# A change to a kernel

A Trainium2 kernel in Tile. Each change is traced through the code before it is run; then its result is given, and at the end why.

## The inputs

From the reference program:

~~~python
kernel_name = 'mk_conv_attn_hybrid_d4_conv_nchw96_1eb0de'
~~~

The reference program's inputs, by name, type and shape:

~~~text
x: float32 [4, 96, 64, 64]
L0_conv_in_norm_g: float32 [96]
L0_conv_in_norm_b: float32 [96]
L0_conv_in_proj_w: float32 [384, 96]
L0_conv_conv_w: float32 [192, 1, 3, 3]
L0_conv_conv_b: float32 [192]
L0_conv_x_proj_w: float32 [4, 38, 192]
L0_conv_dt_w: float32 [4, 192, 6]
L0_conv_dt_b: float32 [4, 192]
L0_conv_A_logs: float32 [768, 16]
L0_conv_Ds: float32 [768]
L0_conv_out_norm_g: float32 [192]
L0_conv_out_norm_b: float32 [192]
L0_conv_out_proj_w: float32 [96, 192]
L1_conv_weight: float32 [96, 96, 3, 3]
L1_conv_bias: float32 [96]
L1_conv_offset_w: float32 [18, 96, 3, 3]
L1_conv_offset_b: float32 [18]
L1_conv_mask_w: float32 [9, 96, 3, 3]
L1_conv_mask_b: float32 [9]
L2_attn_w1: float32 [192, 96]
L2_attn_bn1_gamma: float32 [192]
L2_attn_bn1_beta: float32 [192]
L2_attn_bn1_mean: float32 [192]
L2_attn_bn1_var: float32 [192]
L2_attn_r: float32 [192, 192]
L2_attn_i: float32 [192, 192]
L2_attn_rb: float32 [192]
L2_attn_ib: float32 [192]
L2_attn_w2: float32 [96, 192]
L2_attn_bn2_gamma: float32 [96]
L2_attn_bn2_beta: float32 [96]
L2_attn_bn2_mean: float32 [96]
L2_attn_bn2_var: float32 [96]
L2_ffn_W1: float32 [384, 96]
L2_ffn_b1: float32 [384]
L2_ffn_W2: float32 [96, 384]
L2_ffn_b2: float32 [96]
L3_attn_Wqkv: float32 [96, 288]
L3_attn_bqkv: float32 [288]
L3_attn_Wff: float32 [96, 96]
L3_attn_bff: float32 [96]
L3_ffn_W1: float32 [384, 96]
L3_ffn_b1: float32 [384]
L3_ffn_W2: float32 [96, 384]
L3_ffn_b2: float32 [96]
~~~

## The kernel

This version passes the check below. Parts that the changes do not touch are left out, as marked.

~~~python
from contextlib import ExitStack
import numpy as np
import concourse.bass as bass
import concourse.tile as tile
from concourse import mybir
F32 = mybir.dt.float32
F16 = mybir.dt.float16
BF16 = mybir.dt.bfloat16
F8 = mybir.dt.float8e5
I32 = mybir.dt.int32
U32 = mybir.dt.uint32
AF = mybir.ActivationFunctionType
ALU = mybir.AluOpType
PSUM = bass.MemoryType.PSUM
DRAM = bass.MemoryType.DRAM
B, C, H, W = 4, 96, 64, 64
# ... lines 17 to 19 left out
T = 1024
NT = L // T
CH = 512
NCH = L // CH
# ... lines 24 to 33 left out
def prepare(x, **w):
# ... lines 35 to 86 left out
    om = np.concatenate([ow[0::2], ow[1::2], w["L1_conv_mask_w"].reshape(9, C, 9)])
# ... lines 88 to 136 left out
class Step:
    def __init__(self, work, wait=0.0, holds=0, new=False, takes="", frees=""):
        self.work, self.wait, self.holds, self.new = work, wait, holds, new
        self.takes, self.frees = takes.split(), frees.split()
def cost(pe=0.0, dve=0.0, act=0.0, pool=0.0, **more):
    return Step((pe, dve, act, pool), **more)
def wait(us=0.0, **more):
    return Step((0.0,) * 4, us, **more)
NOTHING = wait()
BLOCKED = object()
PE, DVE, ACT, POOL = range(4)
# ... lines 148 to 151 left out
class Clock:
    def __init__(self):
        self.ends = [0.0] * 4
        self.own = 0.0
# ... lines 156 to 158 left out
    def now(self):
        return max(self.ends[DVE], self.due) if self.own is None else self.own
# ... lines 161 to 163 left out
    def has_room(self, work, ready):
        now = self.now()
        idle = self.idle if self.own is None else self.own
        if self.own is None and work[DVE] and self.beside >= BESIDE:
            return False
        first = next((e for e in (PE, ACT, DVE, POOL) if work[e]), None)
        if ready > (now if first is None else max(self.ends[first], idle)):
            return False
        return all(not w or e <= now + a for w, e, a in zip(work, self.ends, AHEAD))
    def precede(self, work):
        if self.enter and work[DVE] and self.own is None and self.entered + MARGIN <= self.ends[DVE]:
            self.enter()
    def add(self, engine, us, ready):
        self.ends[engine] = max(self.ends[engine], ready) + us
        return self.ends[engine]
    def queue(self, step, ready):
        end = ready
        for engine in (PE, ACT):
            if step.work[engine]:
                end = self.add(engine, step.work[engine], end)
        ends = [end]
        for engine in (DVE, POOL):
            if step.work[engine]:
                ends.append(self.add(engine, step.work[engine], end))
        self.beside += step.work[DVE]
        return max(ends) + step.wait
class Chain:
    def __init__(self, steps, ready):
        self.steps, self.ready = steps, ready
        self.done, self.holds, self.new, self.takes = 0, 0, True, []
        self.kind = steps.gi_code
def pipe(net, chains, width, every=0, lane=None, **tiles):
    chains, active = iter(chains), []
    clock, known, more = net.clock, net.known, True
    end, free = clock.now(), tiles
    while True:
        if more and len(active) < width:
            steps = next(chains, None)
# ... lines 202 to 208 left out
        for n, chain in enumerate(active):
            if chain.new and not net.has_bank(1 + (n > 0 and not active[0].holds)):
                continue
            if any(
                a.done <= chain.done + every
                for a in active[:n]
                if lane is None or (a.kind is lane) == (chain.kind is lane)
            ):
                continue
            if not all(free.get(tag, net.arrived.get(tag, 0)) > 0 for tag in chain.takes):
# ... lines 219 to 224 left out
        for tag in chain.takes:
# ... lines 226 to 234 left out
        for tag in step.frees:
# ... lines 236 to 240 left out
        chain.holds, chain.new, chain.takes = step.holds, step.new, step.takes
        yield None
    yield wait(max(0.0, end - clock.now()))
# ... lines 244 to 247 left out
class Stream:
    def __init__(self, net, work, own=False):
        self.net, self.work, self.ready, self.over, self.piped = net, work, 0.0, False, False
        self.held, self.own = 0, own
    def step(self):
        net = self.net
        net.stream = self
# ... lines 255 to 270 left out
class Net:
    def __init__(self, ctx, tc, ins):
        self.tc, self.nc, self.ins = tc, tc.nc, ins
        nc = self.nc
        self.const = ctx.enter_context(tc.tile_pool(name="const", bufs=1))
        self.dram = ctx.enter_context(tc.tile_pool(name="scratch", bufs=1, space=DRAM))
        self.psum = ctx.enter_context(tc.tile_pool(name="mm", bufs=3, space=PSUM))
# ... lines 278 to 280 left out
        for n in (C, DI):
            t = self.to_row[n] = self.const.tile([128, 65], F32, name=f"to_row{n}")
            nc.vector.memset(t, 0.0)
            nc.vector.memset(t[:, 1:2], 1.0 / n)
        self.eps = self.const.tile([128, 1], F32, name="eps")
        nc.vector.memset(self.eps, 1e-5)
        self.one = self.const.tile([128, 1], F32, name="one")
        nc.vector.memset(self.one, 1.0)
        self.exp_and_log()
        self.sampled = set()
# ... lines 291 to 297 stand in the diff
        self.nc.sync.dma_start(t, src)
        return t
# ... lines 300 to 310 stand in the diff
    def exp_and_log(self):
        self.nc.scalar.preload_act_table_set("natural_log_exp_and_others")
    def in_program_order(self):
        last = {}
        why = mybir.DependencyInfo(mybir.DependencyClass.NoSync, mybir.DependencyReason.DATA)
        for ins in list(self.nc.cur_bb.bb.instructions):
            if not ins.is_executable:
                continue
            if ins.engine in last:
                self.tc.add_manual_dep(ins, last[ins.engine], why, reason="program order")
            last[ins.engine] = ins.name
    def inv_sqrt_steps(self, out, var, tmp, p):
        nc, eps = self.nc, self.eps[:p]
        nc.scalar.activation(out, var, AF.Ln, bias=eps)
        nc.scalar.activation(out, out, AF.Exp, scale=-0.5)
        nc.scalar.activation(tmp, out, AF.Square)
        yield cost(act=1.9)
        nc.vector.scalar_tensor_tensor(tmp, var, eps, tmp, ALU.add, ALU.mult)
        nc.vector.tensor_scalar(tmp, tmp, -0.5, 1.5, ALU.mult, ALU.add)
        nc.vector.tensor_mul(out, out, tmp)
        yield cost(dve=2.2)
# ... lines 332 to 334 left out
    def group_norm_stats(self, x, pool, key, stats, st=None):
        nc = self.nc
        if st is None:
            st = pool.tile([C, NCH, 6], F32, name=f"gnst{key}", tag="gnst")
            for j in range(NCH):
                nc.vector.bn_stats(st[:, j, :], x[:, j * CH : (j + 1) * CH])
# ... lines 341 to 343 left out
        nc.vector.bn_aggr(mv, st)
        yield cost(dve=0.4)
        self.hold(1)
        gm = self.mm(f"gnps{key}", C)
        nc.tensor.matmul(gm[:, 0:1], lhsT=self.grp3, rhs=mv[:, 0:1], start=True, stop=True)
        yield cost(pe=0.3)
# ... lines 350 to 353 left out
        nc.vector.scalar_tensor_tensor(dv[:, 1:2], dv[:, 0:1], dv[:, 0:1], mv[:, 1:2], ALU.mult, ALU.add)
        self.hold(-1)
        yield cost(dve=1.6)
        self.hold(1)
        gv = self.mm(f"gnpv{key}", C)
        nc.tensor.matmul(gv[:, 0:1], lhsT=self.grp3, rhs=dv[:, 1:2], start=True, stop=True)
        yield cost(pe=0.3)
# ... lines 361 to 363 left out
    def centred(self, x, cen, dst, key, pool, bias=None, groups=(0, 1), arriving=False):
        nc = self.nc
        var = self.mm(f"lnv{key}")
        self.hold(1)
        sqs = {}
        def chain(j):
            yield wait(new=True, takes=f"sq x{j}" if arriving else "sq")
            cs = slice(j * CH, (j + 1) * CH)
            pc = self.mm(f"lnc{key}_{j}")
# ... lines 373 to 379 left out
            else:
                nc.scalar.activation(sq, pc, AF.Square, bias=bias)
                nc.scalar.activation(d, view(pc), AF.Identity, bias=bias)
            yield cost(pe=1.1, act=1.2, frees=f"v{j // 4}")
        def sums(r):
            yield wait(takes=f"v{r}")
# ... lines 386 to 393 left out
            yield cost(pe=1.3, frees="sq sq sq sq")
        def chains():
            for r in groups:
                for q in range(4):
                    yield chain(4 * r + q)
                yield sums(r)
        yield from pipe(self, chains(), 5, every=-99, sq=4, v0=-3, v1=-3)
# ... lines 401 to 405 left out
    def spread(self, rstd, j, n, key):
        pb = self.mm(f"lnb{key}_{j}")
        row = self.ident[:, j : j + 1].to_broadcast([128, 128])
# ... lines 409 to 412 left out
class Unit:
    def __init__(self, b, k, step, g, i, q):
# ... lines 415 to 420 left out
        self.key = f"{b}_{k}_{self.j}_{g}_{self.s}"
        self.first_of_block = i == 0 and q == 0
        self.first_of_step = self.first_of_block and g == 0
        self.ts = slice(self.j * T, (self.j + 1) * T)
# ... lines 425 to 427 left out
class Layer0:
    def __init__(self, ctx, net, x1):
        self.net, self.x1 = net, x1
        tc, nc, ins = net.tc, net.nc, net.ins
        wp = ctx.enter_context(tc.tile_pool(name="l0w", bufs=1))
# ... lines 433 to 445 left out
        with tc.tile_pool(name="l0prep", bufs=1) as tp:
# ... lines 447 to 450 left out
            nc.vector.tensor_mul(cw, cw, w_in[:, :256].unsqueeze(1).to_broadcast([C, 9, 256]))
            nc.sync.dma_start(self.wc_d, cw)
        dram = net.dram
        self.u_d = [dram.tile([DI, L], F32, name=f"u{b}") for b in range(B)]
        self.z_d = [dram.tile([DI, L], F32, name=f"z{b}") for b in range(B)]
        self.de_d = [dram.tile([KG, DI, L], F32, name=f"de{b}") for b in range(B)]
        self.du_d = [dram.tile([KG, NCH, DI // 32, 3 * 32, CH], BF16, name=f"du{b}") for b in range(B)]
        self.bc_d = [dram.tile([KG, 2 * NS, L], F32, name=f"bcd{b}") for b in range(B)]
        self.y_d = [dram.tile([KG, DI, L], F32, name=f"y{b}") for b in range(B)]
        self.sp = ctx.enter_context(tc.tile_pool(name="l0s", bufs=2))
# ... lines 461 to 465 left out
    def first(self):
        net = self.net
        tc, nc = net.tc, net.nc
        b = 0
        with tc.tile_pool(name=f"l0u{b}", bufs=1) as up, tc.tile_pool(name=f"l0b{b}", bufs=1) as sm:
# ... lines 471 to 475 left out
            with tc.tile_pool(name=f"l0a{b}", bufs=1) as big, tc.tile_pool(name=f"l0i{b}", bufs=1) as cp:
                pad = big.tile([C, PW, PW], F32, name=f"pad{b}", tag="pad")
                weights = self.conv_weights(b, cp)
# ... lines 479 to 498 left out
    def before(self, b):
        net = self.net
        tc, nc, ins = net.tc, net.nc, net.ins
        with tc.tile_pool(name=f"l0u{b}", bufs=1) as up:
            us = []
            yield from self.inputs(b, up, us)
            with tc.tile_pool(name=f"l0b{b}", bufs=1) as sm:
                xp_a, xp_c = (net.load(q, sm) for q in ("xp_a", "xp_c"))
                dtw = net.load("dtw", sm)
                yield wait(4.0)
                xdbl = {}
                def chains():
                    yield self.projected(b, 0, us, xp_a, xp_c, sm, xdbl, (1, 0))
                    for j in range(NCH):
                        for ks in ((1,), (0, 1), (3,), (2, 3), (0,), (2,)):
                            yield self.steps(b, ks, j, us, dtw, sm, xdbl)
                        if j + 1 < NCH:
                            yield self.projected(b, j + 1, us, xp_a, xp_c, sm, xdbl, (1, 0))
# ... lines 517 to 530 left out
    def inputs(self, b, up, us):
        tc = self.net.tc
        x = self.tokens(b, up, us)
        with tc.tile_pool(name=f"l0a{b}", bufs=1) as big:
            pad = big.tile([C, PW, PW], F32, name=f"pad{b}", tag="pad")
            yield from self.normed_rows(b, x, pad)
            with tc.tile_pool(name=f"l0i{b}", bufs=1) as sm:
                weights = self.conv_weights(b, sm)
                yield wait(4.0)
# ... lines 540 to 543 left out
    def normed_rows(self, b, x, pad):
        net, rows, as_rows = self.net, self.rows, self.as_rows
        tc, nc = net.tc, net.nc
        with tc.tile_pool(name=f"l0n{b}", bufs=2) as sm:
            for edge in (pad[:, 0, :], pad[:, PW - 1, :], pad[:, :, 0], pad[:, :, PW - 1]):
                nc.gpsimd.memset(edge, 0.0)
            yield wait(4.0)
# ... lines 551 to 580 left out
    def conv(self, b, j, pad, us, weights, sm):
        net, rows, as_rows = self.net, self.rows, self.as_rows
# ... lines 583 to 621 left out
        yield cost(pe=2.0, act=3.8)
# ... lines 623 to 626 left out
        yield wait(frees=f"zt c{j}")
    def projected(self, b, j, us, xp_a, xp_c, sm, xdbl, qs, takes=""):
        net = self.net
        nc = net.nc
        cs = slice(j * CH, (j + 1) * CH)
        if takes:
            yield wait(new=True, takes=takes)
# ... lines 634 to 648 left out
    def steps(self, b, ks, j, us, dtw, sm, xdbl):
        net = self.net
# ... lines 651 to 656 left out
        yield wait(new=True, takes="ex lw")
# ... lines 658 to 663 left out
        nc.scalar.activation(ex, ex, AF.Exp, scale=-1.0)
        lw, w1 = tile_of("lw", 2), tile_of("w1", 2)
        nc.scalar.activation(lw, ex, AF.Ln, bias=net.one)
        nc.scalar.activation(w1, ex, AF.Identity, bias=net.one)
        yield cost(pe=2.2 if both else 1.1, act=2.7, holds=1, takes="rl")
        nc.vector.scalar_tensor_tensor(w1, w1, -1.0, ex, ALU.add, ALU.subtract)
        yield cost(dve=0.7, holds=1)
        nc.gpsimd.tensor_sub(lw, lw, w1)
        yield cost(pool=1.3, holds=1)
        nc.vector.scalar_tensor_tensor(pd, pd, 0.0, lw, ALU.max, ALU.add)
        if both and ks[0] % 2 == ks[1] % 2:
            q, xc = ks[0] % 2, us[2]
            own, far = slice(64 * q, 64 * q + 64), slice(64 - 64 * q, 128 - 64 * q)
# ... lines 677 to 691 left out
        yield cost(dve=1.4, holds=1, frees="lw")
        rl = tile_of("rl", 2)
        nc.scalar.copy(rl, pd)
        yield cost(act=0.6)
# ... lines 696 to 698 left out
        yield wait(takes="du", frees="rl")
        du = sm.tile([128, 3, CH], BF16, name=f"du{tk}", tag="du", bufs=2)
        nc.scalar.copy(du[:, 0, :], ex)
        yield cost(act=0.6, new=True)
# ... lines 703 to 706 left out
        yield cost(pe=1.5, act=0.6, holds=1, frees="ex")
# ... lines 708 to 711 left out
        yield cost(pe=0.4, act=0.6)
# ... lines 713 to 717 left out
        yield wait(frees="du")
# ... lines 719 to 777 left out
    def fetch(self, u, before):
# ... lines 779 to 787 left out
            u.state = sp.tile([128, DI // D8], F32, name=f"st{u.key}", tag="st")
# ... lines 789 to 796 left out
        if u.i == 1 and u.s == 1 and (k == 0 or u.back):
            add = u.sums["add"] = sp.tile([128, CH], F32, name=f"ad{u.key}", tag="ad", bufs=1)
# ... lines 799 to 805 left out
    def ring(self, name, n, dtype=F32):
        return self.sp.tile([128, T], dtype, name=name, tag="da", bufs=12)[:, :n]
# ... lines 808 to 824 left out
        self.net.nc.scalar.activation(u.da, u.da, AF.Exp, scale=self.al[:, a : a + 1])
# ... lines 826 to 842 left out
    def recur(self, u, free):
# ... lines 844 to 846 left out
        first = 0.0 if u.step == 0 else u.state[:, u.n : u.n + 1]
# ... lines 848 to 850 left out
    def weigh(self, u):
        if u.step < NT - 1:
            last = 0 if u.back else T - 1
# ... lines 854 to 861 left out
            py = u.sums["py"] = self.ps.tile([128, CH], F32, name=f"py{u.key}", tag="py")
# ... lines 863 to 866 left out
                    nc.tensor.matmul(py[qs], lhsT=m[:, qs], rhs=u.sums["add"], start=True, stop=False)
        py = u.sums["py"]
# ... lines 869 to 878 left out
    def settle(self, u):
        u.sums["yb"] = self.sp.tile([128, CH], F32, name=f"yb{u.key}", tag="yb", bufs=1)
# ... lines 881 to 890 left out
    def behind(self, b, x1=None, st=None):
        net = self.net
        tc, nc, ins = net.tc, net.nc, net.ins
        HB = 2
        while not all((b, 3, j) in self.summed for j in range(NT)):
            yield BLOCKED
        with (
            tc.tile_pool(name=f"l0o{b}", bufs=1, side="right") as big,
            tc.tile_pool(name=f"l0c{b}", bufs=2, side="right") as op,
        ):
# ... lines 901 to 903 left out
            for j0 in range(NCH - HB, -1, -HB):
                rows = H // 2 if x1 is None else H // 4
                if (j0 + HB) * NR % rows == 0:
# ... lines 907 to 913 left out
                    yield wait(4.0)
                while not all((b, 2, j * CH // T) in self.summed for j in range(j0, j0 + HB)):
                    yield BLOCKED
                ends = b == B - 1 and j0 == 0
# ... lines 918 to 920 left out
                var = net.mm(f"va{b}_{j0}")
                key = f"o{b}_{j0}"
                def centred(i):
# ... lines 924 to 930 left out
                    yield wait(5.0)
# ... lines 932 to 934 left out
                    yield cost(pool=3.1 * (not ends), dve=1.4 * ends, new=True)
                    for g, (o, c0, n) in enumerate(((ca, 0, 128), (cc, 128, D2))):
                        pc = net.mm(f"pc{g}{b}_{j}")
# ... lines 938 to 953 left out
                        yield cost(pe=1.1, new=True)
                yield from pipe(self.net, (centred(i) for i in range(HB)), 2)
# ... lines 956 to 962 left out
                def gated(i):
# ... lines 964 to 975 left out
                    for o, n, z, vg, vb in parts:
                        o = o[:, i, :]
                        nc.scalar.activation(o, o, AF.Identity, scale=net.vec(vg, n), bias=net.vec(vb, n))
# ... lines 979 to 986 left out
                    yield cost(pool=2.6 * (not ends), dve=1.4 * ends, new=True)
                    po = net.mm(f"po{b}_{j}")
# ... lines 989 to 997 left out
                    else:
                        nc.vector.bn_stats(st[:, j, :], xr)
                        yield cost(dve=1.4)
                yield from pipe(self.net, (gated(i) for i in range(HB)), 2)
def plain_rows(x, j):
    return x[:, j * CH : (j + 1) * CH].rearrange("p (h w) -> p h w", w=W)
class Layer1:
    def __init__(self, ctx, net, x1, x2):
        self.net, self.x1, self.x2 = net, x1, x2
# ... lines 1007 to 1009 left out
    def cleared(self):
        tc, nc = self.net.tc, self.net.nc
        with tc.tile_pool(name="l1z", bufs=1, side="right") as zp:
# ... lines 1013 to 1015 left out
            for v in self.views:
                for lo in (0, GW - 2):
                    nc.sync.dma_start(v[lo : lo + 2].rearrange("y x d -> x y d"), zero)
                    yield wait(6.0)
                    nc.sync.dma_start(v[:, lo : lo + 2], zero)
                    yield wait(6.0)
    def image(self, b, l0, ctx):
        net = self.net
        tc, nc = net.tc, net.nc
        last = b == B - 1
        if not last:
            yield from l0.behind(b)
        with ExitStack() as own:
            if last:
                kept = ctx.enter_context(tc.tile_pool(name=f"l1x{b}", bufs=1, side="right"))
                x = kept.tile([C, L], F32, name=f"x1_{b}", tag="x")
                st = kept.tile([C, NCH, 6], F32, name=f"gnst1_{b}", tag="gnst")
                yield from l0.behind(b, x, st)
            ix = own.enter_context(tc.tile_pool(name=f"l1i{b}", bufs=1, side="right"))
            idx = ix.tile([128, 288], U32, name=f"idx{b}", tag="idx")
            wt = ix.tile([128, 288, 4], F32, name=f"wt{b}", tag="wt")
            if last:
                slot = l0.wide(f"om{b}")
# ... lines 1039 to 1049 stand in the diff
                        ("over", one, 576, 288),
                        ("fr", two, 0, 288),
                        ("mask", two, 288, 144),
                        ("my0", two, 432, 144),
                        ("my1", two, 576, 144),
                        ("ind", two, 720, 144),
                    ):
                        parts[name] = tile[:, at : at + n]
                    parts["whole"] = l0.ring(f"whole{key}", 288, I32)
                    parts["rest"] = parts["over"]
                    yield from self.positions(key, lambda name, *_: parts[name], om, base, idx, wt, 16 * h, 16)
                    if h:
                        net.arrived["half"] = 1
                yield from self.offsets(b, x, st, om, place_of, l0)
            else:
                x = None
                with tc.tile_pool(name=f"l1o{b}", bufs=1, side="right") as keep:
                    om = keep.tile([128, 32, 27], F32, name=f"om{b}", tag="om")
                    yield from self.offsets(b, None, None, om, None, l0)
                    with tc.tile_pool(name=f"l1p{b}", bufs=1, side="right") as pp:
                        base = net.load("base", pp)
                        yield wait(4.0)
# ... lines 1072 to 1074 left out
                        yield from self.positions(f"{b}", arr, om, base, idx, wt, 0, 32)
            net.sampling_last = b == B - 1
            if b == B - 1:
                net.last_image = x
            yield from self.sample(b, x, idx, wt, l0, place_of if last else None)
        net.sampled.add(b)
    def offsets(self, b, x, st, om, place_of, l0):
        net = self.net
        tc, nc = net.tc, net.nc
        deep, pair = 1 if place_of is None else 4, [None]
        with tc.tile_pool(name=f"l1a{b}", bufs=1, side="right") as pre:
# ... lines 1086 to 1092 left out
            yield wait(3.0)
            stats = []
            yield from net.group_norm_stats(x, pre, f"1_{b}", stats, st)
            mean, rstd = stats
            nmr = pre.tile([C, 1], F32, name=f"nmr{b}", tag="nmr")
            nc.vector.scalar_tensor_tensor(nmr, mean, -1.0, rstd, ALU.mult, ALU.mult)
            yield cost(dve=0.2)
            v = self.views[b % 2]
            def filled(j):
                nc.scalar.activation(Layer0.rows(pad, j), plain_rows(x, j), AF.Identity, scale=rstd, bias=nmr)
                yield cost(act=0.8)
            yield from pipe(net, (filled(j) for j in range(NCH)), 2)
            def table(jj):
                yield wait(new=True, takes="pix")
                if place_of is None:
                    pix = pre.tile([128, 8, C], F32, name=f"pix{b}_{jj}", tag="pix")
                else:
                    pix = l0.ring(f"pix{b}_{jj}", 8 * C).rearrange("p (q c) -> p q c", c=C)
                for h in range(2):
                    pt = net.mm(f"pt{b}_{jj}_{h}")[:, : 4 * C].rearrange("p (q c) -> p q c", c=C)
# ... lines 1113 to 1123 left out
                    yield cost(pe=0.9, act=0.5, new=h == 0)
# ... lines 1125 to 1130 left out
                yield wait(frees="pix")
            def chunk(j):
                r0 = j * NR
                yield wait(new=True, takes="po")
                po = net.mm(f"po{b}_{j}")
# ... lines 1136 to 1147 left out
                yield cost(pe=0.8, holds=1, takes="oc")
                if place_of is None:
                    oc = pre.tile([128, CH], F32, name=f"oc{b}_{j}", tag="oc")
                else:
                    if j % 2 == 0:
                        pair[0] = l0.ring(f"oc{b}_{j}", 2 * CH)
                    oc = pair[0][:, j % 2 * CH : (j % 2 + 1) * CH]
                nc.scalar.activation(oc, po, AF.Identity, bias=net.vec(V_OMB))
                yield cost(act=0.7, new=True, frees="po")
                pm = net.mm(f"pm{b}_{j}")[:, : 4 * 27].rearrange("p (q c) -> p q c", c=27)
                for q in range(4):
                    nc.tensor.matmul(
                        pm[:, q, :], lhsT=oc[:, 128 * q : 128 * q + 128], rhs=net.add4, start=True, stop=True
                    )
                nc.scalar.copy(om[:, 4 * j : 4 * j + 4, :], pm)
                yield cost(pe=0.8, act=0.3, frees=f"oc om{2 * j // NCH}")
            def chains():
                for jj in range(NCH // 2):
                    yield table(jj)
                for j in range(NCH):
# ... lines 1168 to 1174 stand in the diff
        om, idx, wt = om[:, t0 : t0 + nt], idx[:, n0 : n0 + n], wt[:, n0 : n0 + n]
        share = 1.0 if nt == 32 else 0.6
# ... lines 1177 to 1184 stand in the diff
            om[:, :, 0:18].rearrange("p t (s k) -> p s t k", s=2),
# ... lines 1186 to 1192 stand in the diff
        nc.vector.tensor_copy(low, whole)
        yield cost(dve=1.7 * share)
        over = arr("over", 2 * n)
        nc.vector.tensor_tensor(over, low, pos, ALU.is_gt)
        nc.vector.tensor_sub(low, low, over)
        yield cost(dve=2.2 * share)
        fr = arr("fr", 2 * n)
        nc.vector.tensor_sub(fr, pos, low)
        rest = arr("rest", 2 * n)
        nc.vector.tensor_scalar(rest, fr, -1.0, 1.0, ALU.mult, ALU.add)
        yield cost(dve=1.7 * share)
        ind = arr("ind", n)
        nc.vector.scalar_tensor_tensor(ind, low[:, :n], float(GW), low[:, n:], ALU.mult, ALU.add)
        nc.vector.tensor_scalar_add(idx, ind, float(2 * GW + 2))
        yield cost(dve=1.4 * share)
        for dy, wy in enumerate((rest, fr)):
            my = arr(f"my{dy}", n)
            nc.vector.tensor_mul(my, mask, wy[:, :n])
            for dx, wx in enumerate((rest, fr)):
                nc.vector.tensor_mul(wt[:, :, 2 * dy + dx], my, wx[:, n:])
            yield cost(dve=2.5 * share)
    def sample(self, b, x, idx, wt, l0, place_of):
        net = self.net
        tc, nc = net.tc, net.nc
        with tc.tile_pool(name=f"l1g{b}", bufs=1, side="right") as gp:
            last = b == B - 1
            if last:
                wdc = l0.wide(f"wdc{b}")[:C, : 9 * 128].rearrange("p (k c) -> p k c", c=128)
# ... lines 1221 to 1224 left out
            def rows_of(j):
                if last:
                    parts = [l0.ring(f"st{b}_{j}_{q}", 3 * 256)[:C] for q in range(3)]
                    return [p.rearrange("p (k t) -> p k t", t=256) for p in parts]
                st = gp.tile([C, 9, 256], F32, name=f"st{b}_{j}", tag="st")
                return [st[:, 3 * q : 3 * q + 3] for q in range(3)]
            def taps(t, k0):
                yield wait(takes="g half" if last and t >= 16 else "g")
                key = f"{b}_{t}_{k0}"
                j, q = divmod(t, 2)
                cs = slice(j * 256, (j + 1) * 256)
                g = gp.tile([128, 3, 4 * C], F32, name=f"g{key}", tag="g", bufs=6)
                for k in range(3):
                    n = 9 * t + k0 + k
                    nc.gpsimd.indirect_dma_start(
                        out=g[:, k, :],
                        out_offset=None,
                        in_=self.tables[b % 2],
                        in_offset=bass.IndirectOffsetOnAxis(ap=idx[:, n : n + 1], axis=0),
                    )
                    yield cost(pool=1.5, wait=7.0 * (k == 2))
                added = net.own_banks is not None
                for k in range(0 if added else 3):
                    for c in range(4):
                        pixel = g[:, k, c * C : (c + 1) * C]
                        n = 9 * t + k0 + k
                        nc.scalar.activation(pixel, pixel, AF.Identity, scale=wt[:, n, c : c + 1])
# ... lines 1252 to 1264 stand in the diff
                corners = 1 if added else 4
                pt = net.mm(f"ps{key}", C)[:, : 3 * 128].rearrange("p (k t) -> p k t", t=128)
                for k in range(3):
                    for c in range(corners):
                        nc.tensor.matmul(
                            pt[:, k, :],
                            lhsT=g[:, k, c * C : (c + 1) * C],
                            rhs=net.ident,
                            is_transpose=True,
# ... lines 1274 to 1276 left out
                nc.scalar.copy(st[k0 // 3][:, :, 128 * q : 128 * q + 128], pt)
                yield cost(pe=0.4 if added else 1.3, act=0.5, new=True, frees="g")
                if q == 0 or k0 < 6:
                    return
                if last:
                    xr = xo = x[:, cs]
# ... lines 1283 to 1285 left out
                po = net.mm(f"pd{b}_{j}")[:, :256]
                for k in range(9):
                    nc.tensor.matmul(po, lhsT=wdc[:, k, :], rhs=st[k // 3][:, k % 3, :], start=(k == 0), stop=(k == 8))
                    if k % 3 == 2:
                        over = k == 8
                        yield cost(pe=1.4, holds=1, takes="xo" if over else "", frees="st" if over else "")
                if not last:
                    xo = gp.tile([C, 256], F32, name=f"xo1_{b}_{j}", tag="xo")
                nc.vector.scalar_tensor_tensor(xo, po[:C], net.vec(V_L1B, C), xr, ALU.add, ALU.add)
                yield cost(dve=0.5)
                if not last:
                    nc.sync.dma_start(self.x2[b][:, cs], xo)
                elif j % 2:
                    net.arrived[f"x{j // 2}"] = 1
                yield wait(frees="xo")
            def chains():
                if last:
                    yield place_of(1)
                for t in range(4 * NCH):
                    for k0 in (0, 3, 6):
                        yield taps(t, k0)
            yield from pipe(self.net, chains(), 8, lane=taps.__code__, g=6, st=1 + last, xo=1 + last)
class Fourier:
    def __init__(self, ctx, net):
        tc, nc, ins = net.tc, net.nc, net.ins
        self.net = net
        wp = ctx.enter_context(tc.tile_pool(name="l2w", bufs=1))
        self.dft1, self.idft1 = (net.load(q, wp) for q in ("dft1", "idft1"))
        self.rbib = wp.tile([65, DI], F32, name="rbib")
        for q in range(2):
            nc.sync.dma_start(self.rbib[64 * q : 64 * q + 1], ins["rbib"][q : q + 1])
        self.w1 = wp.tile([C + 1, DI], F32, name="w1e")
        nc.sync.dma_start(self.w1[:C], ins["w1"])
        self.rows = wp.tile([128, DI], F32, name="rows")
        for q in range(2):
# ... lines 1321 to 1324 left out
    def prepare(self, tp):
        net = self.net
# ... lines 1327 to 1333 left out
        yield wait(6.0)
# ... lines 1335 to 1343 left out
        yield cost(dve=1.6)
# ... lines 1345 to 1350 left out
        yield cost(dve=1.6)
    def one_matrix(self, d, matrix, key):
        nc = self.net.nc
        def chain(c0):
            pt = self.net.mm(f"f{key}_{c0}").rearrange("p (c j) -> p c j", j=64)
# ... lines 1356 to 1368 left out
        yield from pipe(self.net, (chain(c0) for c0 in range(0, C, 8)), 2)
    def run(self, b, t):
        net = self.net
        tc, nc = net.tc, net.nc
        with tc.tile_pool(name=f"l2b{b}", bufs=1) as big:
            tl = big.tile([C + 1, L], F32, name=f"tl{b}", tag="tl")
            nc.gpsimd.memset(tl[C:], 1.0)
            with tc.tile_pool(name=f"l2n{b}", bufs=2) as pool:
                if b == B - 1:
# ... lines 1378 to 1382 left out
            with tc.tile_pool(name=f"l2s{b}", bufs=2) as pool:
                for g in range(2):
                    yield from self.half(f"{b}_{g}", g, tv, t, pool, pool)
    def half(self, key, g, tv, t, pool, big):
        net = self.net
# ... lines 1388 to 1390 left out
        rows = self.rows[:, ch].unsqueeze(1).to_broadcast([128, 4, C])
        def hidden(m):
            pt = net.mm(f"h{key}_{m}")[:, : 4 * C].rearrange("p (q c) -> p q c", c=C)
# ... lines 1394 to 1403 left out
            nc.vector.scalar_tensor_tensor(d[:, m : m + 4, :], pt, 0.0, rows, ALU.max, ALU.mult)
            if m == 0:
                for p in (0, 64):
                    first = d[p : p + 1, 0, :]
                    nc.vector.tensor_add(first, first, self.rbib[p : p + 1, ch])
            yield cost(dve=0.6)
        yield from pipe(self.net, (hidden(m) for m in range(0, 64, 4)), 3)
        yield from self.one_matrix(d, self.dft1, f"1_{key}")
        def second(k):
            m2 = pool.tile([128, 4, 128], F32, name=f"m2{key}_{k}", tag="m2", bufs=4)
            nc.sync.dma_start(m2, net.ins["dft2"][:, k : k + 4, :])
            yield wait(5.0, new=True)
            pt = net.mm(f"zp{key}_{k}")[:, : 4 * C].rearrange("p (q c) -> p q c", c=C)
# ... lines 1417 to 1420 left out
        yield from pipe(self.net, (second(k) for k in range(0, 64, 4)), 4)
        yield from self.one_matrix(d, self.idft1, f"2_{key}")
        to = t.rearrange("c (n1 n2) -> c n2 n1", n2=64)
        def last(m):
            m2 = pool.tile([128, 8, 64], F32, name=f"i2{key}_{m}", tag="m2", bufs=4)
            nc.sync.dma_start(m2, net.ins["idft2"][:, m : m + 8, :])
            yield wait(5.0, new=True, takes="yt")
            pt = net.mm(f"yp{key}_{m}", C).rearrange("p (q k) -> p q k", k=64)
# ... lines 1429 to 1432 left out
            yield cost(pe=1.7, act=0.6, new=True)
            po = net.mm(f"o{key}_{m}").rearrange("p (q k) -> p q k", k=64)
            nc.tensor.matmul(po, lhsT=self.w2[:, g, :], rhs=yt, start=True, stop=True)
            yield cost(pe=1.15, holds=1, frees="yt")
            nc.vector.tensor_add(to[:, m : m + 8, :], to[:, m : m + 8, :], po[:C])
            yield cost(dve=1.25)
        yield from pipe(self.net, (last(m) for m in range(0, 64, 8)), 4, yt=2)
def normed(net, t, tl, key, pool, groups=(0, 1), arriving=False):
# ... lines 1441 to 1446 left out
        yield cost(pe=1.2, holds=1)
        net.nc.vector.tensor_mul(tl[:C, cs], tl[:C, cs], pb)
        yield cost(dve=0.7)
    yield from pipe(net, (chain(j) for j in chunks(groups)), 3)
def chunks(groups):
    return [4 * r + q for r in groups for q in range(4)]
class Ffn:
    def __init__(self, ctx, net, n, b1, b2):
        nc, tc = net.nc, net.tc
        self.net, self.n = net, n
        wp = ctx.enter_context(tc.tile_pool(name=f"f{n}w", bufs=1))
# ... lines 1458 to 1464 left out
    def prepare(self, tp):
        net, n = self.net, self.n
        w1, w2 = net.load(f"f{n}w1", tp), net.load(f"f{n}w2", tp)
        yield wait(6.0)
        net.nc.gpsimd.tensor_copy(self.w1, w1, saturate=False)
        net.nc.gpsimd.tensor_copy(self.w2, w2, saturate=False)
        yield cost(pool=1.5)
    def run(self, b, t, groups=(0, 1), side="left"):
        net, n = self.net, self.n
        tc, nc = net.tc, net.nc
        b = f"{b}_{groups[0]}"
        with (
            tc.tile_pool(name=f"fb{n}_{b}", bufs=1, side=side) as big,
            tc.tile_pool(name=f"fs{n}_{b}", bufs=2, side=side) as pool,
        ):
            tl = big.tile([C, L], F32, name=f"fl{n}_{b}", tag="tl")
            yield from normed(net, t, tl, f"f{n}_{b}", pool, groups)
            def chunk(j):
                yield wait(takes="xq")
# ... lines 1484 to 1528 left out
class LinearAttention:
    def __init__(self, ctx, net):
        self.net = net
        wp = ctx.enter_context(net.tc.tile_pool(name="l3w", bufs=1))
        self.wkv, self.wqT, self.wff, self.heads = (net.load(q, wp) for q in ("wkv", "wqT", "wff", "heads"))
    def run(self, b, t, groups=(0, 1), side="left", shared=None):
        net = self.net
        tc, nc = net.tc, net.nc
        key = f"{b}_{groups[0]}"
        with (
            tc.tile_pool(name=f"l3b{key}", bufs=1, side=side) as big,
            tc.tile_pool(name=f"l3s{key}", bufs=2, side=side) as pool,
        ):
# ... lines 1542 to 1566 left out
            yield from pipe(self.net, (gram(j) for j in js), 3)
            if shared is None:
                shared = {}
            sums = shared[groups[0]] = pool.tile([C + 1, C + 1], F32, name=f"gr{key}", tag="gr")
            nc.vector.tensor_copy(sums, pg)
            net.hold(-1)
            yield cost(dve=0.3)
            if len(groups) == 1:
                while len(shared) < 2:
                    yield BLOCKED
                if groups[0] == 0:
                    nc.vector.tensor_add(sums, sums, shared[1])
                    yield cost(dve=0.3)
            if groups[0] == 0:
                pk = net.mm(f"pk{b}", C + 1)[:, :C]
                nc.tensor.matmul(pk, lhsT=sums, rhs=self.wkv[:, :C], start=True, stop=True)
# ... lines 1583 to 1585 left out
                pa = net.mm(f"pa{b}", C)[:, :C]
# ... lines 1587 to 1590 left out
            if groups[0] == 0:
                p1 = net.mm(f"p1{b}", C)[:, :128]
# ... lines 1593 to 1596 left out
                p2 = net.mm(f"p2{b}", C + 1)[:, :128]
# ... lines 1598 to 1604 left out
            def chunk(j):
                cs = slice(j * CH, (j + 1) * CH)
                po = net.mm(f"p3{b}_{j}")
                nc.tensor.matmul(po, lhsT=m2, rhs=tl[:, cs], start=True, stop=True)
                yield cost(pe=1.0, holds=1)
                nc.vector.scalar_tensor_tensor(t[:, cs], po[:C], net.vec(V_BFF, C), t[:, cs], ALU.add, ALU.add)
                yield cost(dve=0.8)
            yield from pipe(self.net, (chunk(j) for j in chunks(groups)), 3)
# ... lines 1613 to 1615 left out
class Layers23:
    def __init__(self, ctx, net, x2, out):
        self.net, self.x2, self.out = net, x2, out
        self.ffn2 = Ffn(ctx, net, 2, V_F2B1, V_F2B2)
        self.ffn3 = Ffn(ctx, net, 3, V_F3B1, V_F3B2)
        self.attn = LinearAttention(ctx, net)
        self.fourier = Fourier(ctx, net)
    def prepare(self):
        with self.net.tc.tile_pool(name="l23t", bufs=1) as tp:
            for layer in (self.ffn2, self.ffn3, self.fourier):
                yield from layer.prepare(tp)
    def image(self, b):
        net = self.net
        while b not in net.sampled if b < B - 1 else net.last_image is None:
            yield BLOCKED
        with net.tc.tile_pool(name=f"t{b}", bufs=1) as tp:
            if b < B - 1:
                t = tp.tile([C, L], F32, name=f"t{b}", tag="t")
                net.nc.sync.dma_start(t, self.x2[b])
                yield wait(4.0)
# ... lines 1636 to 1638 left out
            if b < B - 1:
# ... lines 1640 to 1653 left out
            halves = [Stream(net, half(0, "left"), own=True), Stream(net, half(1, "right"))]
# ... lines 1655 to 1658 left out
    net.x1 = x1
def layer1(net, x1, x2):
    net.x2 = x2
def layers23(net, x2, out):
    with ExitStack() as ctx:
        l0 = Layer0(ctx, net, net.x1)
        l1 = Layer1(ctx, net, net.x1, x2)
        def ends():
            yield from l0.first()
            l23 = Layers23(ctx, net, x2, out)
            yield from l23.prepare()
            yield from l0.before(1)
            yield from l0.before(2)
            yield from l0.before(3)
            for b in range(B):
                yield from l23.image(b)
        def middle():
            while not l0.scanned[1]:
                yield BLOCKED
            yield from l1.cleared()
            for b in range(B):
                yield from l1.image(b, l0, ctx)
        streams = net.streams = [Stream(net, ends(), own=True), Stream(net, middle())]
        clock = net.clock
        def go():
            if clock.own is not None and not net.sampling_last:
                return any(stream.step() for stream in streams[::-1])
            return any([stream.step() for stream in (streams if net.sampling_last else streams[::-1])])
        def alone():
            if clock.own is None:
                clock.own = max(clock.ends)
            if not go():
                clock.own += 0.5
        for goes in l0.scan():
            if not goes:
                alone()
                continue
            if clock.own is not None:
                clock.due = max(clock.due, clock.own + PACE)
                clock.idle = max(clock.idle, clock.due)
                clock.own = None
# ... lines 1700 to 1706 stand in the diff
def kernel(**inputs):
    import concourse.bacc as bacc
    from concourse.bass_utils import run_bass_kernel_spmd
    arrays = {f"in_{n}": v for n, v in prepare(**{n: np.asarray(v) for n, v in inputs.items()}).items()}
    nc = bacc.Bacc("TRN2", target_bir_lowering=False, num_devices=1)
    ins = {
        n[3:]: nc.dram_tensor(n, v.shape, mybir.dt.from_np(v.dtype), kind="ExternalInput").ap()
        for n, v in arrays.items()
    }
    out = nc.dram_tensor("out_0", (B, C, L), F32, kind="ExternalOutput").ap()
    with tile.TileContext(nc) as tc, ExitStack() as ctx:
        net = Net(ctx, tc, ins)
        between = ctx.enter_context(tc.tile_pool(name="between", bufs=1, space=DRAM))
        x1 = between.tile([B, C, L], F32, name="x1")
        x2 = between.tile([B, C, L], F32, name="x2")
# ... lines 1722 to 1725 left out
    return r.results[0]["out_0"].reshape(B, C, H, W)
~~~

## The check

Each version is built for the chip and then run in the instruction-level simulator with its race detector on. The run must end, and the outputs must be finite and agree with the reference within bounds. A version can fail by a data race, a semaphore race, a deadlock, NaN or inf, wrong values, a read of memory that it has not written, or a refusal by the build. The simulator fills memory that was never written with NaN and refuses most reads of bytes that still belong to an earlier tile. Tile gives a tile its slot at its first write; tiles of one tag take their slots in the order in which the code first writes them, while other ready work may be reordered; a deadlock over slots is found when the kernel is built.

## Change 1, to the kernel above

~~~diff
--- before.py
+++ after.py
@@ -291,7 +291,7 @@
         self.sampling_last = False
         self.arrived, self.last_image = {}, None
         self.clock, self.known, self.streams, self.stream = Clock(), {}, [], None
-        self.own_banks = None
+        self.own_banks, self.turn = None, 0
     def load(self, name, pool, tag=None):
         src = self.ins[name]
         t = pool.tile(list(src.shape), F32, name="w_" + name, tag=tag or "w_" + name)
@@ -300,11 +300,15 @@
     def vec(self, col, n=128, p0=0):
         return self.vecs[p0 : p0 + n, col : col + 1]
     def mm(self, name, p=128):
-        own = self.own_banks and self.stream.own
-        return (self.own_banks if own else self.psum).tile([128, CH], F32, name=name, tag="mm")[:p]
+        if not (self.own_banks and self.stream.own):
+            return self.psum.tile([128, CH], F32, name=name, tag="mm")[:p]
+        self.turn += B - 1 in self.sampled
+        if self.turn % 5 > 2:
+            return self.sums.tile([128, CH], F32, name=name, tag="acc")[:p]
+        return self.own_banks.tile([128, CH], F32, name=name, tag="mm")[:p]
     def has_bank(self, n=1):
         if self.own_banks:
-            return self.stream.held + n <= (5 if self.stream.own else 3)
+            return self.stream.held + n <= (5 if self.stream.own and B - 1 in self.sampled else 3)
         return sum(stream.held for stream in self.streams) + n <= 3
     def hold(self, n):
         self.stream.held += n
@@ -1039,11 +1043,19 @@
                 om = slot[:, : 32 * 27].rearrange("p (t k) -> p t k", k=27)
                 base = slot[:, 32 * 27 : 32 * 27 + 576].rearrange("p (s n) -> p s n", s=2)
                 nc.sync.dma_start(base, net.ins["base"])
+                second = l0.ring(f"fr{b}_1", T)
+                def mask_of():
+                    yield wait(takes="om1")
+                    self.masked(om[:, 16:], second[:, 288 : 288 + 144])
+                    yield cost(act=3.0)
                 def place_of(h):
+                    if h is None:
+                        yield from mask_of()
+                        return
                     yield wait(takes=f"om{h}" if h == 0 else "")
                     key = f"{b}_{h}"
                     parts = {}
-                    one, two = l0.ring(f"pos{key}", T), l0.ring(f"fr{key}", T)
+                    one, two = l0.ring(f"pos{key}", T), second if h else l0.ring(f"fr{key}", T)
                     for name, tile, at, n in (
                         ("pos", one, 0, 288),
                         ("low", one, 288, 288),
@@ -1168,7 +1180,12 @@
                     yield chunk(j)
                     if place_of is not None and j == 3:
                         yield place_of(0)
+                    if place_of is not None and j == 7:
+                        yield place_of(None)
             yield from pipe(net, chains(), 4, every=-99, oc=min(deep, 2), pix=deep, po=min(deep, 2), om0=-3, om1=-3)
+    def masked(self, om, mask):
+        self.net.nc.scalar.activation(mask.rearrange("p (t k) -> p t k", k=9), om[:, :, 18:27], AF.Sigmoid)
+        self.net.exp_and_log()
     def positions(self, key, arr, om, base, idx, wt, t0, nt):
         nc = self.net.nc
         n0, n = 9 * t0, 9 * nt
@@ -1177,8 +1194,8 @@
         def v4(a):
             return a.rearrange("p (s t k) -> p s t k", s=2, k=9)
         mask = arr("mask", n)
-        nc.scalar.activation(mask.rearrange("p (t k) -> p t k", k=9), om[:, :, 18:27], AF.Sigmoid)
-        self.net.exp_and_log()
+        if t0 == 0:
+            self.masked(om, mask)
         pos = arr("pos", 2 * n)
         nc.vector.tensor_add(
             v4(pos),
@@ -1186,7 +1203,7 @@
             base[:, :, n0 : n0 + n].rearrange("p s (t k) -> p s t k", k=9),
         )
         nc.vector.tensor_scalar(pos, pos, -2.0, float(H), ALU.max, ALU.min)
-        yield cost(dve=1.3 * share, act=3.0)
+        yield cost(dve=1.3 * share, act=3.0 * (t0 == 0))
         whole = arr("whole", 2 * n, I32)
         nc.vector.tensor_copy(whole, pos)
         low = arr("low", 2 * n)
@@ -1252,13 +1269,22 @@
                     if k < 2:
                         yield cost(act=0.7)
                 if added:
-                    weights = wt[:, 9 * t + k0 : 9 * t + k0 + 3, :].unsqueeze(3).to_broadcast([128, 3, 4, C])
-                    pixels = g.rearrange("p k (c d) -> p k c d", c=4)
-                    nc.vector.tensor_mul(pixels, pixels, weights)
-                    nc.vector.tensor_add(g[:, :, : 2 * C], g[:, :, : 2 * C], g[:, :, 2 * C :])
-                    nc.vector.tensor_add(g[:, :, :C], g[:, :, :C], g[:, :, C : 2 * C])
+                    acc = net.sums.tile([128, CH], F32, name=f"acc{key}", tag="acc")
+                    acc = acc[:, : 3 * C].rearrange("p (k d) -> p k d", d=C)
+                    for k in range(3):
+                        n = 9 * t + k0 + k
+                        nc.scalar.activation(acc[:, k, :], g[:, k, :C], AF.Identity, scale=wt[:, n, 0:1])
+                    yield cost(act=1.1)
+                    for c in range(1, 4):
+                        for k in range(3):
+                            n = 9 * t + k0 + k
+                            pixel = g[:, k, c * C : (c + 1) * C]
+                            to = g[:, k, :C] if c == 3 else acc[:, k, :]
+                            nc.vector.scalar_tensor_tensor(
+                                to, pixel, wt[:, n, c : c + 1], acc[:, k, :], ALU.mult, ALU.add
+                            )
                 first = q == 0 and k0 == 0
-                yield cost(dve=2.6 * added, act=0.7 * (not added), new=True, takes="st" if first else "")
+                yield cost(dve=2.4 * added, act=0.7 * (not added), new=True, takes="st" if first else "")
                 if first:
                     sts[j] = rows_of(j)
                 st = sts[j]
@@ -1700,7 +1726,8 @@
             while go():
                 pass
         l0.banks.close()
-        net.own_banks = ctx.enter_context(net.tc.tile_pool(name="own", bufs=5, space=PSUM))
+        net.own_banks = ctx.enter_context(net.tc.tile_pool(name="own", bufs=3, space=PSUM))
+        net.sums = ctx.enter_context(net.tc.tile_pool(name="sums", bufs=2, space=PSUM))
         while not all(stream.over for stream in streams):
             alone()
         net.in_program_order()
~~~

### Trace

1. The diff, hunk by hunk.
 - `Net.__init__`: adds `self.turn = 0`.
 - `mm`: an own stream draws from `own_banks` or, by `self.turn % 5 > 2`, from `self.sums` under tag "acc".
 - `has_bank`: the own limit is 5 only when `B - 1 in self.sampled`, otherwise 3.
 - `image`: `second` is a ring tile (tag "da", 12 slots) named at the start; `mask_of` writes columns 288:432 of it; `place_of(None)` is new.
 - `offsets`: queues `place_of(None)` after chunk 7.
 - `masked`/`positions`: the sigmoid moves out and runs inside `positions` only for `t0 == 0`.
 - `taps`: the weighted corner sum moves into a PSUM tile `acc`, using ACT for corner 0 and DVE for corners 1 to 3.
 - `layers23`: the own pool falls from 5 to 3 bufs, and a "sums" pool of 2 is added.

2. PSUM space. `[128, CH]` F32 with CH = 512 is 2048 bytes, one bank. The base pool has 3, own 3 and sums 2, so 8 banks, as 3 + 5 was. `l0.banks.close()` still precedes both pools. Space closes.

3. Is `net.sums` defined before use? `added = net.own_banks is not None` becomes true only after the assignment to `own_banks`; the next line assigns `net.sums` with no `yield` between. `mm` reaches `self.sums` only when `own_banks` is set. Closed.

4. Mask, image 3. `place_of(1)` builds `two = second`, and its parts give `("mask", two, 288, 144)`. `mask_of` writes `second[:, 288 : 288 + 144]` from `om[:, 16:]`, columns 18:27: 16 × 9 = 144 elements, viewed as "p (t k)". In `positions` with t0 = 16, nt = 16, n = 144, the same bytes are read as `mask`. The name `fr3_1` is made once, since `second if h` skips the other call. Columns 0:288 (`fr`) and 432 on are still written inside `positions`.

5. Does the mask run before `om` is filled? `takes="om1"` with `om1=-3`; chunks 4 to 7 each free `om{2*j//NCH}`: with NCH = 8, j = 4 gives om1 and so does j = 7. The count is -3, -2, -1, 0, 1, so the step runs only after chunk 7. The copies into `om` and the sigmoid are both ACT instructions, and Tile tracks the dependency as well. The pipe ends only when its chains are done, so sampling begins with the mask issued.

6. For h = 0 and for the other images t0 is 0, so `if t0 == 0` runs `self.masked(om, mask)` after `om` has been sliced to `om[:, t0 : t0 + nt]`. `exp_and_log()` follows the sigmoid in both places, which restores the set that the later Ln and Exp calls need.

7. Does holding `second` longer exhaust "da"? A slot is given at the first write, not at `ring(...)`, so `second` takes one at `mask_of`, after the last `oc` write of chunk 7. Later needs are `pos`, `whole` and up to two groups of three `st` tiles: 1 + 2 + 6 = 9 of 12. The `pix` and `oc` tiles of `offsets` have their readers issued when that pipe ends. The ring closes.

8. Operands of the new tap. `acc[:, : 3 * C]` is 288 of 512 columns in one bank. ACT writes F32 to PSUM, which is a 4-byte dtype. `scalar_tensor_tensor` reads `pixel` from SBUF and `acc` from PSUM: one PSUM tensor input, and the Trainium skill's PSUM page allows at most one for a VectorE instruction. The scalar `wt[:, n, c : c + 1]` is [128, 1] F32 and does not count as a tensor.

9. Values. Trip k = 0: ACT writes w0·g0; c = 1 and c = 2 update `acc` in place; c = 3 writes `g[:, 0, :C]` from corner 3 and `acc`. Trip k = 2 is the same at its own columns. The destination `g[:, k, :C]` was last read by ACT before DVE began on the tile. Then `corners = 1` transposes exactly `g[:, k, 0:C]`. So the sum of four corners is kept. Tile serialises ACT and DVE on the bank, so no collision arises between them.

10. Slots of "acc". Can three taps write `acc` before the first one's DVE is issued? `every=0` asks `a.done > chain.done`, which leaves chain n at the DVE step while n+1 and n+2 do their ACT step, so the count alone permits three. A third ACT write would then wait for DVE of tap n. That is a cycle only if something ahead of that DVE work in DVE order needs ACT work behind the third write. Taps are spaced by three `cost(pool=1.5)` gathers, 4.5 each, against 1.1 of ACT and 2.4 of DVE. The DVE step takes no bank or tag, since its `takes="st"` gates only the following step. Normal spacing puts the DVE work of n ahead; the choosing lines 219 to 224 are left out, so this is unlikely rather than impossible.

11. Can `mm` compete with `acc` during sampling? `self.turn += B - 1 in self.sampled` adds 0 until `net.sampled.add(3)`, which follows `yield from self.sample(...)`. Until then turn is 0, `0 % 5 > 2` is false, and the own stream uses its 3 banks with limit 3. Closed.

12. After sampling, turns 1, 2 go to own, 3, 4 to sums, 5, 6, 7 to own, 8, 9 to sums. Any five consecutive tiles use 3 + 2 banks, so a rotating window fits. Does a long-held tile break it? `var` of `centred` is held, but each `pc` has its readers `activation(sq, pc...)` and `activation(d, view(pc)...)` in the same step, so its bank's release is already issued. `normed` holds `pb` over one step in a pipe 3 wide: three consecutive turns fit. The `p3` chunks likewise.

13. The weak point is a tile held across unequal lifetimes: `pg` with a `gram` pipe of 3; the FFN chunk's lines are left out. If both sums slots were held and a third sums turn came, PE would stall for a reader issued later; it closes into a cycle when that reader, or something ahead of it on its engine, needs work behind the stalled write. At the switch, up to three own tiles could be held when turn 1 asks own for another; again a stall needs such an ordering to become a deadlock. No printed line shows it.

14. Weighing. Mask bytes, table order, tap arithmetic, PSUM operand rule and bank total all close. The riskiest new access is the `acc` write from a two-slot tag, bounded by the DVE step that takes no resource and by the gather spacing; the split bank rotation is next. The residual fault would be a deadlock over slots at build. The forecast is that the version passes.

Verdict before the run: it passes the check (chance of passing: 66 in 100).

### Result

The version deadlocked.

~~~text
DeadlockException: Deadlock detected!
Tile g3_11_6_51491 (needed by I-51494, InstDMACopy from kernel.py::1256) is waiting for a slot of tag 'g' of pool 'l1g3' (bufs=6); all of that tag's slots are held by g3_10_0_51230, g3_10_3_51261, g3_10_6_51293, g3_11_0_51348, g3_11_3_51423, g3_9_6_51203.
Tile acc3_10_6_51455 (needed by I-51456, InstActivation from kernel.py::1276) is waiting for a slot of tag 'acc' of pool 'sums' (bufs=2); all of that tag's slots are held by acc3_10_0_51373, acc3_10_3_51407.
Tile phf2_2_0_4_2_51474 (needed by I-51475, InstMatmult from kernel.py::1522) is waiting for a slot of tag 'mm' of pool 'own' (bufs=3); all of that tag's slots are held by phf2_2_0_4_0_51468, phf2_2_0_4_1_51471, pof2_2_0_3_51461.
If the tiles on a line above must be live at the same time, raise bufs= for their tag or give some of them another tag.
  line 1744, in kernel: with tile.TileContext(nc) as tc, ExitStack() as ctx:
~~~

## Trying a fix

Step 10 names the fault: ACT stops at I-51456 for `acc3_10_6`; `acc3_10_0` and `acc3_10_3` keep both slots, their DVE readers traced later. The `yield cost(act=1.1)` permits this. A repair must trace each tap's readers before the next `acc`; dropping that yield does so without new counts.

~~~diff
--- before.py
+++ after.py
@@ -1275,5 +1275,4 @@
                         n = 9 * t + k0 + k
                         nc.scalar.activation(acc[:, k, :], g[:, k, :C], AF.Identity, scale=wt[:, n, 0:1])
-                    yield cost(act=1.1)
                     for c in range(1, 4):
                         for k in range(3):
@@ -1285,5 +1284,5 @@
                             )
                 first = q == 0 and k0 == 0
-                yield cost(dve=2.4 * added, act=0.7 * (not added), new=True, takes="st" if first else "")
+                yield cost(dve=2.4 * added, act=1.1 if added else 0.7, new=True, takes="st" if first else "")
                 if first:
                     sts[j] = rows_of(j)
~~~

With three ACT writes and nine DVE reads of `acc` in one step, a later `acc` waits only for instructions traced earlier, so program order cannot close that cycle. Space is unchanged. The shifted step count alters the interleaving, and the rotation of `mm` after sampling, with a held `pg` or own tiles held at the switch, may still hide a slot deadlock. A pass is likelier than not. Chance of passing: 73 in 100.

The patched version passed the check.

The run confirms that the build orders this version and that its outputs agree; the patched version was not run on a chip. The patch cures the fault, since each tap's `acc` readers are issued with its writes. It gives up the scheduling point between corner 0 on ACT and the DVE corners, where other steps could be issued. The try's "must trace each tap's readers before the next `acc`" is too strict: with two slots a tap's readers have to be issued only before the second `acc` after its own, and a credit of two would ensure that as well. Both edits ran together. The forecast's doubt about a held `pg` guessed at left-out lines.

## Why change 1 failed

The deciding rule: `in_program_order` chains each engine's instructions in issue order, so a write that waits for a slot is safe when the slot's last reader was issued earlier; the rule comes from the code. If that reader is issued later, the build deadlocks when something ahead of the reader needs work behind the waiting write. Here I-51456 is the earliest of the three waits, so the readers that it waits for were issued after it; which DVE instruction stands ahead of them is not printed. Before the change the corner sum stayed in `g`, whose credit `g=6` equals its bufs and returns only after the transposes and the copy are issued, so the tap's sum needed no further slot.

On a chip. The build stops while the instructions are being ordered, so no program exists and nothing reaches a chip.

The trace in hindsight. Step 10 reached the place and dropped it: "the count alone permits three", then "Normal spacing puts the DVE work of n ahead". It assumed that estimated costs order the steps. Costs only steer the choice: `has_room` refuses a step when an engine's estimated end lies too far ahead, so, where the left-out lines ask it before a step, a DVE busy with the other stream can hold back tap n's DVE step while ACT steps go on. "The DVE step takes no bank or tag" is true but leaves out such a gate. The pipe call's `g=6, st=1 + last, xo=1 + last` has no entry for the two `acc` slots, and `g=6` lets six taps be in flight; both were printed.

Step 14 then called that step and the spacing a bound, though neither is one. Step 13 looked for a PE stall over `mm` tiles, in the sums turns or in the own banks at the switch after sampling; here the stall over an own bank comes during sampling and is likely a consequence. Step 11 holds: `turn` stays 0 during image 3's sampling, so the rotation of `mm` plays no part in this failure.

To carry over. When a pipelined step gains a tile from a small pool that a later step releases, check that the last reader of a slot's old tile is issued before the write that waits for the slot, for instance by a credit of at most its bufs that is taken before the first write and returned with the last reader, or by issuing writes and readers in one step; estimated step costs do not bound how many are live.
